# A change to a kernel

A Trainium2 kernel in Tile. Each change is traced through the code before it is run; then its result is given, and at the end why.

## The reference

~~~python
import numpy as np
import jax
import jax.numpy as jnp
def _softmax(x, axis=-1):
    return jax.nn.softmax(x, axis=axis)
def _gelu(x):
    return jax.nn.gelu(x, approximate=True)
def _silu(x):
    return jax.nn.silu(x)
def _sigmoid(x):
    return jax.nn.sigmoid(x)
def _layernorm(x, axis=-1, eps=1e-05):
    m = jnp.mean(x, axis=axis, keepdims=True)
    v = jnp.var(x, axis=axis, keepdims=True)
    return (x - m) / jnp.sqrt(v + eps)
def _scatter_add(tgt, idx, src, axis=0):
    return tgt.at[idx].add(src)
def _segment_sum(src, seg, n):
    return jax.ops.segment_sum(src, seg, n)
kernel_name = 'mk_prb_d1_jaxref_r8_6bbae1'
def setup_inputs(seed: int=0):
    np.random.seed(seed)
    _w = jnp.asarray
    def _L0_attn_setup():
        import jax, jax.numpy as jnp
        import numpy as np
        B, S, E = (4, 128, 128)
        H = 16
        D = E // H
        key = jax.random.key(seed)
        kx, kq, kk, kv, ko = jax.random.split(key, 5)
        scale = 1.0 / np.sqrt(2.0 * E)
        return {'x': jax.random.normal(kx, (B, S, E), dtype=jnp.float32), 'Wq': jax.random.normal(kq, (E, E), dtype=jnp.float32) * scale, 'Wk': jax.random.normal(kk, (E, E), dtype=jnp.float32) * scale, 'Wv': jax.random.normal(kv, (E, E), dtype=jnp.float32) * scale, 'Wo': jax.random.normal(ko, (E, E), dtype=jnp.float32) * scale}
    _L0_attn_in = _L0_attn_setup()
    def _L0_ffn_setup():
        import jax, jax.numpy as jnp
        import numpy as np
        S, B, H = (256, 1, 128)
        N_HEADS = 16
        HEAD_DIM = H // N_HEADS
        E, K, F = (8, 2, 256)
        EPS = 1e-05
        def layernorm(x, w, b):
            mu = jnp.mean(x, axis=-1, keepdims=True)
            var = jnp.mean(jnp.square(x - mu), axis=-1, keepdims=True)
            return (x - mu) * jax.lax.rsqrt(var + EPS) * w + b
        key = jax.random.key(seed)
        ks = jax.random.split(key, 8)
        std = 0.02
        return {'x': jax.random.normal(ks[0], (S, B, H), dtype=jnp.float32), 'ln1_w': jnp.ones((H,), jnp.float32), 'ln1_b': jnp.zeros((H,), jnp.float32), 'in_proj_w': jax.random.normal(ks[1], (3 * H, H), jnp.float32) * std, 'in_proj_b': jnp.zeros((3 * H,), jnp.float32), 'out_proj_w': jax.random.normal(ks[2], (H, H), jnp.float32) * std, 'out_proj_b': jnp.zeros((H,), jnp.float32), 'ln2_w': jnp.ones((H,), jnp.float32), 'ln2_b': jnp.zeros((H,), jnp.float32), 'router_w': jax.random.normal(ks[3], (E, H), jnp.float32) * std, 'w1': jax.random.normal(ks[4], (E, H, F), jnp.float32) * std, 'w2': jax.random.normal(ks[5], (E, F, H), jnp.float32) * std}
    _L0_ffn_in = _L0_ffn_setup()
    _d = {'L0_attn_x': _L0_attn_in['x'], 'L0_attn_Wq': _L0_attn_in['Wq'], 'L0_attn_Wk': _L0_attn_in['Wk'], 'L0_attn_Wv': _L0_attn_in['Wv'], 'L0_attn_Wo': _L0_attn_in['Wo'], 'L0_ffn_ln1_w': _L0_ffn_in['ln1_w'], 'L0_ffn_ln1_b': _L0_ffn_in['ln1_b'], 'L0_ffn_in_proj_w': _L0_ffn_in['in_proj_w'], 'L0_ffn_in_proj_b': _L0_ffn_in['in_proj_b'], 'L0_ffn_out_proj_w': _L0_ffn_in['out_proj_w'], 'L0_ffn_out_proj_b': _L0_ffn_in['out_proj_b'], 'L0_ffn_ln2_w': _L0_ffn_in['ln2_w'], 'L0_ffn_ln2_b': _L0_ffn_in['ln2_b'], 'L0_ffn_router_w': _L0_ffn_in['router_w'], 'L0_ffn_w1': _L0_ffn_in['w1'], 'L0_ffn_w2': _L0_ffn_in['w2']}
    _x0 = _d['L0_attn_x']
    _d['L0_attn_x'] = jax.random.normal(jax.random.fold_in(jax.random.key(seed), 1), (32, 256, 128), dtype=_x0.dtype)
    del _x0
    return _d
def reference(L0_attn_x, L0_attn_Wq, L0_attn_Wk, L0_attn_Wv, L0_attn_Wo, L0_ffn_ln1_w, L0_ffn_ln1_b, L0_ffn_in_proj_w, L0_ffn_in_proj_b, L0_ffn_out_proj_w, L0_ffn_out_proj_b, L0_ffn_ln2_w, L0_ffn_ln2_b, L0_ffn_router_w, L0_ffn_w1, L0_ffn_w2):
    def _L0_attn_ref(x, Wq, Wk, Wv, Wo):
        import jax, jax.numpy as jnp
        import numpy as np
        B, S, E = (4, 128, 128)
        H = 16
        D = E // H
        b, s, e = x.shape
        def split_heads(t):
            return t.reshape(b, s, H, D).transpose(0, 2, 1, 3)
        q = split_heads(x @ Wq)
        k = split_heads(x @ Wk)
        v = split_heads(x @ Wv)
        qc = q - q.mean(axis=-1, keepdims=True)
        kc = k - k.mean(axis=-1, keepdims=True)
        cov = jnp.einsum('bhsd,bhtd->bhst', qc, kc) / D
        q_var = jnp.var(q, axis=-1, ddof=1)
        k_var = jnp.var(k, axis=-1, ddof=1)
        var_comp = q_var[..., :, None] * k_var[..., None, :] / D
        scores = cov + var_comp
        attn = jax.nn.softmax(scores, axis=-1)
        out = jnp.einsum('bhst,bhtd->bhsd', attn, v)
        out = out.transpose(0, 2, 1, 3).reshape(b, s, e)
        return out @ Wo
    def _L0_ffn_ref(x, ln1_w, ln1_b, in_proj_w, in_proj_b, out_proj_w, out_proj_b, ln2_w, ln2_b, router_w, w1, w2):
        import jax, jax.numpy as jnp
        import numpy as np
        S, B, H = (256, 1, 128)
        N_HEADS = 16
        HEAD_DIM = H // N_HEADS
        E, K, F = (8, 2, 256)
        EPS = 1e-05
        def layernorm(x, w, b):
            mu = jnp.mean(x, axis=-1, keepdims=True)
            var = jnp.mean(jnp.square(x - mu), axis=-1, keepdims=True)
            return (x - mu) * jax.lax.rsqrt(var + EPS) * w + b
        s, b, h = x.shape
        hn = layernorm(x, ln1_w, ln1_b)
        qkv = hn @ in_proj_w.T + in_proj_b
        q, k, v = jnp.split(qkv, 3, axis=-1)
        q = q.reshape(s, b, N_HEADS, HEAD_DIM)
        k = k.reshape(s, b, N_HEADS, HEAD_DIM)
        v = v.reshape(s, b, N_HEADS, HEAD_DIM)
        scores = jnp.einsum('sbnd,tbnd->bnst', q, k) / np.sqrt(HEAD_DIM)
        causal = jnp.tril(jnp.ones((s, s), bool))
        scores = jnp.where(causal[None, None], scores, -jnp.inf)
        probs = jax.nn.softmax(scores, axis=-1)
        attn = jnp.einsum('bnst,tbnd->sbnd', probs, v).reshape(s, b, h)
        attn = attn @ out_proj_w.T + out_proj_b
        x1 = x + attn
        hn2 = layernorm(x1, ln2_w, ln2_b).reshape(s * b, h)
        logits = hn2 @ router_w.T
        rp = jax.nn.softmax(logits, axis=-1)
        topw, topi = jax.lax.top_k(rp, K)
        gates = jnp.sum(jax.nn.one_hot(topi, E, dtype=hn2.dtype) * topw[..., None], axis=1)
        hmid = jax.nn.gelu(jnp.einsum('th,ehf->tef', hn2, w1), approximate=False)
        y = jnp.einsum('tef,efh->th', hmid * gates[:, :, None], w2)
        return x1 + y.reshape(s, b, h)
    x = L0_attn_x
    xn = _layernorm(x, axis=-1)
    x = x + _L0_attn_ref(xn, L0_attn_Wq, L0_attn_Wk, L0_attn_Wv, L0_attn_Wo) + _L0_ffn_ref(xn, L0_ffn_ln1_w, L0_ffn_ln1_b, L0_ffn_in_proj_w, L0_ffn_in_proj_b, L0_ffn_out_proj_w, L0_ffn_out_proj_b, L0_ffn_ln2_w, L0_ffn_ln2_b, L0_ffn_router_w, L0_ffn_w1, L0_ffn_w2)
    return x
_drawn_inputs = setup_inputs
def setup_inputs(seed=0):
    import zlib
    import numpy as np
    out = dict(_drawn_inputs(seed))
    spreads = {'L0_ffn_ln1_w': (1.0, 0.6),
     'L0_ffn_ln1_b': (0.0, 0.8),
     'L0_ffn_in_proj_b': (0.0, 0.643),
     'L0_ffn_out_proj_b': (0.0, 0.1),
     'L0_ffn_ln2_w': (1.0, 0.6),
     'L0_ffn_ln2_b': (0.0, 0.8)}
    factors = {'L0_attn_Wq': 8.0,
     'L0_attn_Wk': 8.0,
     'L0_attn_Wv': 3.477,
     'L0_attn_Wo': 3.471,
     'L0_ffn_in_proj_w': 5.426,
     'L0_ffn_out_proj_w': 3.585,
     'L0_ffn_router_w': 8.0,
     'L0_ffn_w1': 8.0,
     'L0_ffn_w2': 8.0}
    for name, (base, spread) in spreads.items():
        noise = np.random.default_rng([zlib.crc32(name.encode()), seed]).standard_normal(out[name].shape)
        drawn = base * np.exp(spread * noise) if base else spread * noise
        out[name] = jnp.asarray(drawn.astype(out[name].dtype))
    for name, factor in factors.items():
        out[name] = (out[name] * factor).astype(out[name].dtype)
    return out
~~~

## The kernel

This version passes the check below. Parts that the changes do not touch are left out, as marked.

~~~python
import math
from contextlib import ExitStack
import numpy as np
import concourse.bass as bass
import concourse.tile as tile
from concourse import mybir
# ... lines 7 to 12 stand in the diff
AX = mybir.AxisListType
PSUM = bass.MemoryType.PSUM
P = 128
NB = 32
SEQ = 256
NH, HD = 16, 8
NE, FF = 8, 256
NCHUNK = 16
NTILE = 64
BLK = 256
NBLK = 2 * NTILE * P // BLK + NE - 1
ROW = P + 1
EPS = 1e-5
NEG = -1.0e30
C_ID = 0
C_PAD = C_ID + P
C_VAR = C_PAD + 2 * P
# ... lines 30 to 37 stand in the diff
C_BLK = C_ONES + P
C_BEFORE = C_BLK + NBLK
C_ALL = C_BEFORE + NE * NE
def constants():
    c = np.zeros((P, C_ALL), np.float32)
    c[:, C_ID:C_ID + P] = np.eye(P)
    for n in range(NH):
        g, m = n // 2 % 2, n // 4 * 2 + n % 2
        for d in range(HD):
            c[8 * n:8 * n + 8, C_PAD + g * P + 16 * m + d] -= 1.0 / HD
            c[8 * n + d, C_PAD + g * P + 16 * m + d] += 1.0
    for m in range(8):
        c[16 * m:16 * m + 8, C_VAR + 16 * m + 8] = 1.0 / (HD - 1)
        c[16 * m + 9, C_ONE9] = 1.0
# ... lines 52 to 58 stand in the diff
    c[:, C_ONES:C_ONES + P] = 1.0
    c[:, C_BLK:C_BLK + NBLK] = BLK * np.arange(NBLK)
    e = np.arange(NE)
    c[:, C_BEFORE:C_BEFORE + NE * NE] = (e[None, :] < e[:, None]).reshape(1, -1)
    return c
@with_exitstack
def block_kernel(
    ctx: ExitStack,
    tc: tile.TileContext,
    x: bass.AP,
    Wq: bass.AP,
    Wk: bass.AP,
    Wv: bass.AP,
    Wo: bass.AP,
# ... lines 73 to 81 left out
    w1: bass.AP,
    w2: bass.AP,
    consts: bass.AP,
    out: bass.AP,
):
    nc = tc.nc
    ctx.enter_context(nc.allow_non_contiguous_dma(reason="vectors over partitions"))
    xv = x.rearrange("s (i c k) e -> i c s k e", c=4, k=4)
    cp = ctx.enter_context(tc.tile_pool(name="cp", bufs=1))
    cst = cp.tile([P, C_ALL], F32, name="cst")
    nc.sync.dma_start(cst, consts)
    ident = cst[:, C_ID:C_ID + P]
    cpad = cst[:, C_PAD:C_PAD + 2 * P]
# ... lines 95 to 102 stand in the diff
    lg = cp.tile([P, NTILE, NE], F32, name="lg")
    dp = ctx.enter_context(tc.tile_pool(name="dp", bufs=1, space=bass.MemoryType.DRAM))
    resd = dp.tile([NB, SEQ, P], F32, name="resd")
    xsd = dp.tile([NBLK * BLK, ROW], F32, name="xsd")
    ysd = dp.tile([NBLK * BLK, P], F32, name="ysd")
    posd = dp.tile([NB, SEQ, 2], I32, name="posd")
    xsd_views = dram_disjoint_views(xsd, 2 * NTILE)
    rv = resd.rearrange("s (i c k) e -> i c s k e", c=4, k=4)
    vec = cp.tile([P, 7], F32, name="vec")
    for n, v in enumerate((ln1_w, ln1_b, ln2_w, ln2_b)):
        nc.gpsimd.dma_start(vec[:, n:n + 1], v.rearrange("(p o) -> p o", o=1))
    nc.gpsimd.dma_start(vec[:, 4:7], in_proj_b.rearrange("(t p) -> p t", p=P))
    l1w, l1b, l2w, l2b = (vec[:, n:n + 1] for n in range(4))
# ... lines 116 to 121 stand in the diff
    nc.vector.tensor_scalar(one9s, half, one9, None, ALU.mult)
    mhalf = cp.tile([P, 4, 1], F32, name="mhalf")
    nc.vector.memset(mhalf, -0.5)
    wv = cp.tile([P, P], F32, name="wv")
    wo = cp.tile([P, P], F32, name="wo")
    inT = cp.tile([P, 3, P], F32, name="inT")
# ... lines 128 to 133 stand in the diff
        opw = ld.tile([P, P], F32, name="opw")
        nc.scalar.dma_start(opw, out_proj_w)
        rw = ld.tile([NE, P], F32, name="rw")
        nc.scalar.dma_start(rw, router_w)
        qkw = ld.tile([P, 2, P], F32, name="qkw")
        nc.scalar.dma_start(qkw[:, 0, :], Wq)
        nc.scalar.dma_start(qkw[:, 1, :], Wk)
        nc.scalar.dma_start(wv, Wv)
        nc.scalar.dma_start(wo, Wo)
        pt = pld.tile([P, 4, P], F32, tag="pt", name="pt0")
# ... lines 144 to 151 stand in the diff
        nc.tensor.transpose(pt[:, 2, 0:NE], rw, ident[0:NE, 0:NE])
        qkT = ld.tile([P, 2, P], F32, name="qkT")
        nc.vector.tensor_copy(qkT, pt[:, 0:2, :])
        nc.vector.tensor_copy(rT, pt[:, 2, 0:NE])
        for n in range(2):
# ... lines 157 to 320 stand in the diff
    ) as b2, tc.tile_pool(name="c2", bufs=2) as c2, tc.tile_pool(
        name="psc", bufs=3, space=PSUM
    ) as psc, tc.tile_pool(name="pav", bufs=1, space=PSUM) as pav, tc.tile_pool(
        name="pb", bufs=1, space=PSUM
    ) as pb:
        NV = 3
        vaugs = []
        for n in range(NV):
            va = b1.tile([P, 2, NH, 32], F32, tag=f"va{n}", name=f"va{n}")
            nc.gpsimd.memset(va, 0.0)
            for h in range(2):
                nc.gpsimd.memset(
                    va.rearrange("p i (m h) d -> p (i m) h d", h=2)[:, :, h, 16 + h:17 + h], 1.0
                )
            vaugs.append(va)
        mts = []
        for n in range(2):
            mt = b1.tile([P, 2, P], F32, tag=f"mt{n}", name=f"mt{n}")
            nc.gpsimd.memset(mt, 0.0)
            mts.append(mt)
        NU = 2 * NB
        xs, ot, qas, kas, pps, sqs, exs, pos, oas, res = {}, {}, {}, {}, {}, {}, {}, {}, {}, {}
        def gather(s):
            xs[s] = b2.tile([P, SEQ], F32, tag="xs", name=f"xs{s}", bufs=3)
            nc.gpsimd.tensor_copy(xs[s].rearrange("p (i c k) -> p i c k", c=4, k=4), xs_all[:, :, :, :, s])
            res[s] = b2.tile([P, 2, P], F32, tag="res", name=f"res{s}", bufs=NB // 2 + 4)
            nc.sync.dma_start(res[s], resd[s].rearrange("(i t) e -> t i e", t=P))
        def values(s):
            pv = pb.tile([P, 2, P], F32, tag="pb", name=f"bv{s}")
            for ti in range(2):
                nc.tensor.matmul(pv[:, ti, :], xs[s][:, ti * P:(ti + 1) * P], wv, start=True, stop=True)
            vo = vaugs[s % NV].rearrange("p i (m h) d -> p (i m) h d", h=2)
            pi = pv.rearrange("p i (m h d) -> p (i m) h d", h=2, d=HD)
            for h in range(2):
                nc.scalar.copy(vo[:, :, h, 8 * h:8 * h + 8], pi[:, :, h])
        def project(u):
            s, g = divmod(u, 2)
            pps[u] = pp = pb.tile([P, 2, SEQ], F32, tag="pb", name=f"pp{u}")
# ... lines 359 to 362 left out
        def variances(u):
            pp = pps[u]
            nc.tensor.matmul(pp, cvar, sqs.pop(u), start=False, stop=True, skip_group_check=True)
            qas[u] = qa = b2.tile([P, SEQ], F32, tag="qa", name=f"qa{u}", bufs=4)
            nc.scalar.copy(qa, pp[:, 0, :])
        def keys(u):
            pp = pps.pop(u)[:, 1, :]
            kas[u] = ka = b2.tile([P, 2, SEQ], F32, tag="ka", name=f"ka{u}", bufs=4)
            nc.vector.tensor_scalar(ka[:, 0, :], pp, one9, half[:, 0:1], ALU.add, ALU.mult)
            nc.scalar.activation(ka[:, 1, :], pp, AF.Identity, bias=one9s[:, 1:2], scale=half[:, 1:2])
        def scores(t):
            sm, sT = [], []
            for x in range(2):
                if 0 <= t + LEAD + x < 8 * NU:
                    y = t + LEAD + x
                    sm.append((y, psc.tile([P, 2, SEQ], F32, tag="sm", name=f"sm{y}")))
                if 0 <= t + x < 8 * NU:
                    y = t + x
                    sT.append((y, psc.tile([P, 2, SEQ], F32, tag="sT", name=f"sT{y}")))
            for i in range(2):
                for y, sc in sm:
                    u, h, r = y // 8, y // 4 % 2, 32 * (y % 4)
                    nc.tensor.matmul(
                        sc[:, i, :], qas[u][r:r + 32, i * P:(i + 1) * P], kas[u][r:r + 32, h, :],
                        start=True, stop=True,
                    )
                for y, sc in sT:
                    u, h, r = y // 8, y // 4 % 2, 32 * (y % 4)
                    nc.tensor.matmul(
                        sc[:, i, :], kas[u][r:r + 32, h, i * P:(i + 1) * P], qas[u][r:r + 32, :],
                        start=True, stop=True,
                    )
            for y, sc in sm:
                o = 32 * (y % 4) + 16 * (y // 4 % 2) + 9
                nc.vector.tensor_reduce(mts[y // 8 % 2][:, :, o:o + 1], sc, AX.X, ALU.max, negate=True)
            for y, sc in sT:
                exs[y] = b2.tile([P, 2, SEQ], F32, tag="ex", name=f"ex{y}", bufs=10)
                nc.scalar.activation(exs[y], sc, AF.Exp, scale=1.0 / HD)
        def lessen(u):
            pm_ = pb.tile([P, 2, P], F32, tag="pb", name=f"pm{u}")
            for si in range(2):
                nc.tensor.transpose(pm_[:, si, :], mts[u % 2][:, si, :], ident)
            nc.vector.tensor_tensor(qas[u], qas[u], pm_.rearrange("p i s -> p (i s)"), ALU.add)
        def weigh(u, h):
            s, g = divmod(u, 2)
            if h == 0:
                pos[u] = pav.tile([P, SEQ], F32, tag="pav", name=f"pav{u}")
            for ti in range(2):
                for j in range(4):
                    nc.tensor.matmul(
                        pos[u][32 * j:32 * j + 32, :],
                        vaugs[s % NV][:, ti, 4 * j + 2 * g + h, :],
                        exs[8 * u + 4 * h + j][:, ti, :],
                        start=(h == 0 and ti == 0),
                        stop=(h == 1 and ti == 1),
                    )
            if h == 1:
                oas[u] = b2.tile([P, SEQ], F32, tag="oa", name=f"oa{u}")
                nc.scalar.copy(oas[u], pos.pop(u))
        def divide(u):
            s, g = divmod(u, 2)
            pt = pav.tile([P, 2, P], F32, tag="pav", name=f"pt{u}")
            oa = oas.pop(u)
            for si in range(2):
                nc.tensor.transpose(pt[:, si, :], oa[:, si * P:(si + 1) * P], ident)
            ptv = pt.rearrange("p i (j r) -> p (i j) r", r=32)
            den = b2.tile([P, 8, 2], F32, tag="den", name=f"den{u}")
            nc.vector.reciprocal(den, ptv[:, :, 16:18])
            if g == 0:
                ot[s] = b2.tile([P, 2, P], F32, tag="ot", name=f"ot{s}")
            nc.vector.tensor_tensor(
                ot[s].rearrange("p i (j g h d) -> p (i j) g h d", g=2, h=2, d=HD)[:, :, g],
                ptv[:, :, 0:16].rearrange("p a (h d) -> p a h d", d=HD),
                den.unsqueeze(3).to_broadcast([P, 8, 2, HD]),
                ALU.mult,
            )
        def turn(s):
            pt = pb.tile([P, 2, P], F32, tag="pb", name=f"po{s}")
            o = ot.pop(s)
            for si in range(2):
                nc.tensor.transpose(pt[:, si, :], o[:, si, :], ident)
            oT = b2.tile([P, SEQ], F32, tag="oT", name=f"boT{s}")
            nc.vector.tensor_copy(oT, pt.rearrange("p i s -> p (i s)"))
            return oT
        def close(s, oT):
            py = pb.tile([P, 2, P], F32, tag="pb", name=f"py{s}")
            for i in range(2):
                nc.tensor.matmul(py[:, i, :], oT[:, i * P:(i + 1) * P], wo, start=True, stop=True)
            nc.vector.tensor_tensor(res[s], res[s], py, ALU.add)
# ... lines 452 to 456 left out
        io = iota.unsqueeze(1).to_broadcast(all8)
        def over8(ap):
            return ap.to_broadcast(all8)
        def first_max(src, m, oh):
            t = gt["t"]
            yield nc.vector.tensor_reduce(m, src, AX.X, ALU.max)
            yield nc.vector.tensor_tensor(t, src, over8(m), ALU.is_equal)
            yield nc.vector.tensor_tensor(t, t, io, ALU.mult)
            yield nc.vector.tensor_reduce(gt["m"], t, AX.X, ALU.min)
            yield nc.vector.tensor_tensor(oh, io, over8(gt["m"]), ALU.is_equal)
        def route():
# ... lines 468 to 471 left out
            yield nc.vector.tensor_reduce(m, lg, AX.X, ALU.max)
            yield nc.vector.tensor_tensor(lg, lg, over8(m), ALU.subtract)
            yield nc.scalar.activation(lg, lg, AF.Exp)
            yield nc.vector.tensor_reduce(m, lg, AX.X, ALU.add)
            yield nc.vector.reciprocal(m, m)
            yield nc.vector.tensor_tensor(lg, lg, over8(m), ALU.mult)
            yield from first_max(lg, g1, oh1)
            yield nc.vector.scalar_tensor_tensor(lg, oh1, -2.0, lg, ALU.mult, ALU.add)
            yield from first_max(lg, g2, oh2)
            a, b = r_tile("cnt0", NTILE, NE), r_tile("cnt1", NTILE, NE)
            yield nc.vector.tensor_tensor(a, oh1, oh2, ALU.add)
            d = 1
            while d < NTILE:
                yield nc.vector.tensor_tensor(b[:, d:], a[:, d:], a[:, 0:NTILE - d], ALU.add)
# ... lines 486 to 489 left out
            nc.tensor.matmul(pc[:, 0, :], cst[:, C_TRI:C_TRI + P], a[:, NTILE - 1, :], start=True, stop=True)
            nc.tensor.matmul(pc[:, 1, :], cst[:, C_ONES:C_ONES + P], a[:, NTILE - 1, :], start=True, stop=True)
            n8 = r_tile("n8", 2, NE)
            yield nc.vector.tensor_copy(n8, pc)
            cmp1 = r_tile("cmp1", NE, NBLK)
            blks = cst[:, C_BLK:C_BLK + NBLK]
            yield nc.vector.tensor_tensor(
                cmp1,
                n8[:, 1, :].unsqueeze(2).to_broadcast([P, NE, NBLK]),
                blks.unsqueeze(1).to_broadcast([P, NE, NBLK]),
# ... lines 500 to 502 left out
            yield nc.vector.tensor_reduce(nb, cmp1, AX.X, ALU.add)
            yield nc.vector.tensor_scalar(nb, nb, float(BLK), None, ALU.mult)
            cmp2 = r_tile("cmp2", NE, NE)
            before = cst[:, C_BEFORE:C_BEFORE + NE * NE].rearrange("p (a b) -> p a b", b=NE)
            yield nc.vector.tensor_tensor(
                cmp2, before, nb.rearrange("p e o -> p o e").to_broadcast([P, NE, NE]), ALU.mult
            )
            base = r_tile("base", NE, 1)
            yield nc.vector.tensor_reduce(base, cmp2, AX.X, ALU.add)
            yield nc.vector.tensor_tensor(nb, base, nb, ALU.add)
            yield nc.vector.tensor_tensor(
                cmp1.rearrange("p e n -> p (e n)").rearrange("p (n e) -> p n e", e=NE),
                blks.unsqueeze(2).to_broadcast([P, NBLK, NE]),
                nb.rearrange("p e o -> p o e").to_broadcast([P, NBLK, NE]),
                ALU.is_ge,
            )
            eb = r_tile("eb", NBLK, 1)
            yield nc.vector.tensor_reduce(
                eb, cmp1.rearrange("p e n -> p (e n)").rearrange("p (n e) -> p n e", e=NE), AX.X, ALU.add
            )
            ebi = r_tile("ebi", NBLK, 1, dt=I32)
            yield nc.vector.tensor_scalar(ebi, eb, float(NE - 1), None, ALU.min)
            yield nc.vector.tensor_tensor(
                n8[:, 0, :], n8[:, 0, :], base.rearrange("p e o -> p (e o)"), ALU.add
            )
            yield nc.vector.tensor_scalar(n8[:, 0, :], n8[:, 0, :], -1.0, None, ALU.add)
            yield nc.vector.tensor_tensor(a, a, n8[:, 0:1, :].to_broadcast(all8), ALU.add)
            posi = r_tile("posi", NTILE, 2, dt=I32)
            for n, oh in enumerate((oh1, oh2)):
                yield nc.vector.tensor_tensor(oh, oh, a, ALU.mult)
                yield nc.vector.tensor_reduce(m, oh, AX.X, ALU.add)
# ... lines 534 to 544 left out
            for n in range(2):
                yield nc.gpsimd.tensor_copy(zx[:, :, P:ROW], gt[f"g{n + 1}"])
                for k in range(NTILE):
                    yield nc.gpsimd.indirect_dma_start(
                        xsd_views[n * NTILE + k],
                        bass.IndirectOffsetOnAxis(ap=posi[:, k, n:n + 1], axis=0),
                        zx[:, k, :],
                        None,
                    )
        xb, wb, hb, yb = {}, {}, {}, {}
        def fetch(n):
            xb[n] = c2.tile([P, 2, ROW], F32, tag="xb", name=f"xb{n}", bufs=5)
            nc.sync.dma_start(xb[n], xsd[n * BLK:(n + 1) * BLK].rearrange("(p j) w -> p j w", j=2))
            e = nc.sync.value_load(gt["ebi"][0:1, n, :], min_val=0, max_val=NE - 1)
            w1b = c2.tile([P, FF], F32, tag="w1b", name=f"w1b{n}", bufs=5)
            w2b = c2.tile([P, 2, P], F32, tag="w2b", name=f"w2b{n}", bufs=5)
# ... lines 561 to 563 left out
        def enter(n):
            px = psc.tile([P, 2, P], F32, tag="sT", name=f"px{n}")
            for j in range(2):
                nc.tensor.transpose(px[:, j, :], xb[n][:, j, 0:P], ident)
            hb[n] = c2.tile([P, BLK], F32, tag="xT", name=f"xT{n}")
            nc.scalar.activation(
                hb[n], px.rearrange("p j t -> p (j t)"), AF.Identity, bias=l2b, scale=l2w
            )
        def hidden(n):
            ph = psc.tile([P, 2, BLK], F32, tag="sm", name=f"ph{n}")
            xT = hb.pop(n)
            for f in range(2):
                nc.tensor.matmul(ph[:, f, :], wb[n][0][:, f * P:(f + 1) * P], xT, start=True, stop=True)
            yb[n] = c2.tile([P, 2, BLK], F32, tag="ge", name=f"ge{n}")
            nc.scalar.activation(yb[n], ph, AF.Gelu)
        def leave(n):
            pe = psc.tile([P, 2, P], F32, tag="sT", name=f"pe{n}")
            ge, w2b = yb.pop(n), wb.pop(n)[1]
# ... lines 582 to 586 left out
            ye = c2.tile([P, 2, P], F32, tag="ye", name=f"ye{n}", bufs=3)
            x = xb.pop(n)
            nc.vector.tensor_tensor(ye, pe, x[:, :, P:ROW].to_broadcast([P, 2, P]), ALU.mult)
            nc.sync.dma_start(ysd[n * BLK:(n + 1) * BLK].rearrange("(p j) h -> p j h", j=2), ye)
        def experts():
            for n in range(4):
                fetch(n)
            for n in range(-2, NBLK):
                if n >= 0 and n + 4 < NBLK:
                    fetch(n + 4)
                if n + 2 < NBLK:
                    enter(n + 2)
                if 0 <= n + 1 < NBLK:
# ... lines 600 to 602 left out
        def combine(ss):
            for n in range(2):
                for s in ss:
                    for ti in range(2):
                        yield nc.gpsimd.indirect_dma_start(
# ... lines 608 to 611 left out
                            compute_op=ALU.add,
                        )
            for s in ss:
                nc.sync.dma_start(out[s].rearrange("(i t) e -> t i e", t=P), res.pop(s))
        LEAD = 14
        oTs = {}
        todo = []
        done = 0
        def some(n):
            while n > 0 and todo:
                if next(todo[0], None) is None:
                    todo.pop(0)
                else:
                    n -= 1
        with tc.manual_schedule():
# ... lines 627 to 679 left out
def kernel(**inputs):
# ... lines 681 to 684 left out
    for name, a in [*((n, inputs[n]) for n in _INS), ("consts", constants())]:
        a = np.ascontiguousarray(a)
        arrays[f"in_{name}_dram"] = a
        args.append(nc.dram_tensor(f"in_{name}_dram", a.shape, mybir.dt.from_np(a.dtype), kind="ExternalInput").ap())
    args.append(nc.dram_tensor("out_0_dram", (NB, SEQ, P), F32, kind="ExternalOutput").ap())
# ... lines 690 to 693 left out
~~~

## The check

Each version is built for the chip and then run in the instruction-level simulator with its race detector on. The run must end, and the outputs must be finite and agree with the reference within bounds. A version can fail by a data race, a semaphore race, a deadlock, NaN or inf, wrong values, a read of memory that it has not written, or a refusal by the build. The simulator fills memory that was never written with NaN and refuses most reads of bytes that still belong to an earlier tile. Tile gives a tile its slot at its first write; tiles of one tag take their slots in the order in which the code first writes them, while other ready work may be reordered; a deadlock over slots is found when the kernel is built.

## Change 1, to the kernel above

~~~diff
--- before.py
+++ after.py
@@ -7,6 +7,7 @@
 from concourse._compat import with_exitstack
 from concourse.ap import dram_disjoint_views
 F32 = mybir.dt.float32
+BF16 = mybir.dt.bfloat16
 I32 = mybir.dt.int32
 AF = mybir.ActivationFunctionType
 ALU = mybir.AluOpType
@@ -30,8 +31,7 @@
 C_ONE9 = C_VAR + P
 C_HALF = C_ONE9 + 1
 C_M4 = C_HALF + 2
-C_MV = C_M4 + 4
-C_CAUSAL = C_MV + P
+C_CAUSAL = C_M4 + 4
 C_IOTA = C_CAUSAL + 32
 C_TRI = C_IOTA + NE
 C_ONES = C_TRI + P
@@ -52,7 +52,6 @@
     p = np.arange(P)
     c[p, C_HALF + (p // 16) % 2] = 1.0
     c[p, C_M4 + (p // 8) % 4] = 1.0
-    c[:, C_MV:C_MV + P] = (p[:, None] // 32) == ((p[None, :] // 8) % 4)
     c[:, C_CAUSAL:C_CAUSAL + 32] = np.where(np.arange(32)[None, :] <= (p % 32)[:, None], 0.0, NEG)
     c[:, C_IOTA:C_IOTA + NE] = np.arange(NE) - NE
     c[:, C_TRI:C_TRI + P] = p[:, None] < p[None, :]
@@ -95,8 +94,6 @@
     cvar = cst[:, C_VAR:C_VAR + P]
     one9 = cst[:, C_ONE9:C_ONE9 + 1]
     half = cst[:, C_HALF:C_HALF + 2]
-    maskv = cst[:, C_MV:C_MV + P]
-    causal = cst[:, C_CAUSAL:C_CAUSAL + 32]
     iota = cst[:, C_IOTA:C_IOTA + NE]
     xnT = cp.tile([P, NCHUNK, 512], F32, name="xnT")
     zx = cp.tile([P, NTILE, ROW], F32, name="zx")
@@ -116,6 +113,10 @@
     bq, bk, bv = (vec[:, n:n + 1] for n in range(4, 7))
     bout = cp.tile([P, P], F32, name="bout")
     nc.gpsimd.dma_start(bout, out_proj_b.partition_broadcast(P))
+    identb = cp.tile([P, P], BF16, name="identb")
+    nc.vector.tensor_copy(identb, ident)
+    causalb = cp.tile([P, 32], BF16, name="causalb")
+    nc.vector.tensor_copy(causalb, cst[:, C_CAUSAL:C_CAUSAL + 32])
     bk4 = cp.tile([P, 4], F32, name="bk4")
     nc.vector.tensor_scalar(bk4, cst[:, C_M4:C_M4 + 4], bk, None, ALU.mult)
     one9s = cp.tile([P, 2], F32, name="one9s")
@@ -128,6 +129,15 @@
     outT = cp.tile([P, P], F32, name="outT")
     rT = cp.tile([P, NE], F32, name="rT")
     wqk = cp.tile([P, 2, 2, P], F32, name="wqk")
+    axs = ExitStack()
+    ax = axs.enter_context(tc.tile_pool(name="ax", bufs=7))
+    def load(i):
+        xt = ax.tile([P, 4, P], F32, tag="xt", name=f"xt{i}")
+        for c in range(4):
+            nc.sync.dma_start(xt[32 * c:32 * c + 32], xv[i, c])
+        return xt
+    AHEAD = 5
+    xts = {i: load(i) for i in range(AHEAD)}
     with tc.tile_pool(name="ld", bufs=1) as ld, tc.tile_pool(name="pld", bufs=2, space=PSUM) as pld:
         ipw = ld.tile([P, 3, P], F32, name="ipw")
         nc.scalar.dma_start(ipw, in_proj_w.rearrange("(t p) e -> p t e", p=P))
@@ -144,8 +154,17 @@
         for n in range(3):
             nc.tensor.transpose(pt[:, n, :], ipw[:, n, :], ident)
         nc.tensor.transpose(pt[:, 3, :], opw, ident)
-        nc.vector.tensor_copy(inT, pt[:, 0:3, :])
+        nc.vector.tensor_copy(inT[:, 0:2, :], pt[:, 0:2, :])
+        nc.vector.tensor_copy(
+            inT[:, 2, :].rearrange("p (j g d) -> p j g d", j=4, g=4),
+            pt[:, 2, :].rearrange("p (g j d) -> p j g d", j=4, g=4),
+        )
         nc.vector.tensor_copy(outT, pt[:, 3, :])
+        bvs = ld.tile([P, P], F32, name="bvs")
+        nc.vector.tensor_copy(bvs, bv.to_broadcast([P, P]))
+        pbo = pld.tile([P, P], F32, tag="pt", name="pbo")
+        nc.tensor.matmul(pbo, bvs, outT, start=True, stop=True)
+        nc.vector.tensor_tensor(bout, bout, pbo, ALU.add)
         pt = pld.tile([P, 4, P], F32, tag="pt", name="pt1")
         nc.tensor.transpose(pt[:, 0, :], qkw[:, 0, :], ident)
         nc.tensor.transpose(pt[:, 1, :], qkw[:, 1, :], ident)
@@ -157,164 +176,229 @@
             pw = pld.tile([P, 2 * P], F32, tag="pt", name=f"pw{n}")
             nc.tensor.matmul(pw, qkT[:, n, :], cpad, start=True, stop=True)
             nc.vector.tensor_copy(wqk[:, n].rearrange("p g m -> p (g m)"), pw)
-    def norm_stats(pool, src, tag, i):
-        st = pool.tile([P, 4, 6], F32, tag="st", name=f"st{tag}{i}")
-        mv = pool.tile([P, 4, 2], F32, tag="mv", name=f"mv{tag}{i}")
-        for k in range(4):
-            nc.vector.bn_stats(st[:, k, :], src[:, k, :])
-            nc.vector.bn_aggr(mv[:, k, :], st[:, k, :])
-        rs = pool.tile([P, 4, 1], F32, tag="rs", name=f"rs{tag}{i}")
-        nc.gpsimd.tensor_scalar(rs, mv[:, :, 1:2], EPS, None, ALU.add)
-        nc.gpsimd.tensor_tensor(rs, rs, mhalf, ALU.pow)
-        return mv, rs
-    def normalise(dst, src, mv, rs):
-        for k in range(4):
-            nc.vector.tensor_scalar(
-                dst[:, k, :], src[:, k, :], mv[:, k, 0:1], rs[:, k, :], ALU.subtract, ALU.mult
-            )
-    with tc.tile_pool(name="a2", bufs=2) as a2, tc.tile_pool(
+    with tc.tile_pool(name="a1", bufs=1) as a1, tc.tile_pool(name="a2", bufs=2) as a2, tc.tile_pool(
         name="pm", bufs=4, space=PSUM
-    ) as pm, tc.tile_pool(name="psc", bufs=2, space=PSUM) as psc:
+    ) as pm, tc.tile_pool(name="psc", bufs=1, space=PSUM) as psc:
+        kbs, vs, vbs = [], [], []
+        for n in range(3):
+            if n < 2:
+                v = a1.tile([P, 4, 4, 4, HD + 1], F32, tag=f"v{n}", name=f"v{n}")
+                nc.gpsimd.memset(v.rearrange("p k j g d -> p (k j g) d")[:, :, HD:HD + 1], 1.0)
+                vs.append(v)
+            vb = a1.tile([P, 4, 4, 4, 4 * (HD + 1)], F32, tag=f"vb{n}", name=f"vb{n}")
+            nc.gpsimd.memset(vb, 0.0)
+            vbs.append(vb)
+        NZ = 43
+        zero = a1.tile([P, 1, NBLK * BLK * ROW // P // NZ], F32, tag="zero", name="zero")
+        nc.gpsimd.memset(zero, 0.0)
+        nc.sync.dma_start(
+            xsd.rearrange("(p r) w -> p (r w)", p=P).rearrange("p (n w) -> p n w", n=NZ),
+            zero.to_broadcast([P, NZ, NBLK * BLK * ROW // P // NZ]),
+        )
+        rss, r2s, mvs, xns, zns, xbs, hTs, qTs, kbt, scs, prs, pTs, pps, os, oTs, x1s = ({} for _ in range(16))
+        def stats(src, tag, i):
+            st = a2.tile([P, 4, 6], F32, tag="st", name=f"st{tag}{i}")
+            mv = a2.tile([P, 4, 2], F32, tag=f"mv{tag}", name=f"mv{tag}{i}")
+            for k in range(4):
+                nc.vector.bn_stats(st[:, k, :], src[:, k, :])
+                nc.vector.bn_aggr(mv[:, k, :], st[:, k, :])
+            rs = a2.tile([P, 4, 1], F32, tag=f"rs{tag}", name=f"rs{tag}{i}")
+            nc.gpsimd.tensor_scalar(rs, mv[:, :, 1:2], EPS, None, ALU.add)
+            nc.gpsimd.tensor_tensor(rs, rs, mhalf, ALU.pow)
+            return mv, rs
+        def norms(i):
+            xt = xts[i]
+            mv, rs = stats(xt, "a", i)
+            r2 = a2.tile([P, 4, 1], F32, tag="r2", name=f"r2{i}")
+            nc.gpsimd.tensor_tensor(r2, rs, rs, ALU.mult)
+            nc.gpsimd.tensor_tensor(r2, r2, mv[:, :, 1:2], ALU.mult)
+            nc.gpsimd.tensor_scalar(r2, r2, EPS, None, ALU.add)
+            nc.gpsimd.tensor_tensor(r2, r2, mhalf, ALU.pow)
+            xn = a2.tile([P, 4, P], F32, tag="xn", name=f"xn{i}")
+            for k in range(4):
+                nc.vector.tensor_scalar(
+                    xn[:, k, :], xt[:, k, :], mv[:, k, 0:1], rs[:, k, :], ALU.subtract, ALU.mult
+                )
+            zn = a2.tile([P, 4, P], F32, tag="zn", name=f"zn{i}")
+            nc.gpsimd.tensor_tensor(zn, xn, r2.to_broadcast([P, 4, P]), ALU.mult)
+            xb = a2.tile([P, 4, P], F32, tag="xb", name=f"xb{i}", bufs=5)
+            nc.gpsimd.tensor_tensor(xb, xn, bout.unsqueeze(1).to_broadcast([P, 4, P]), ALU.add)
+            xns[i], zns[i], xbs[i] = xn, zn, xb
         def transposed(src, tag, i):
             pt = pm.tile([P, 4, P], F32, tag="pm", name=f"pt{tag}{i}")
             for k in range(4):
                 nc.tensor.transpose(pt[:, k, :], src[:, k, :], ident)
             return pt.rearrange("p k t -> p (k t)")
-        def load(i):
-            xt = a2.tile([P, 4, P], F32, tag="xt", name=f"xt{i}", bufs=3)
-            for c in range(4):
-                nc.sync.dma_start(xt[32 * c:32 * c + 32], xv[i, c])
-            return xt
-        def front(i, xt):
-            mv, rs = norm_stats(a2, xt, "a", i)
-            xn = a2.tile([P, 4, P], F32, tag="xn", name=f"xn{i}")
-            normalise(xn, xt, mv, rs)
-            nc.scalar.copy(xnT[:, i, :], transposed(xn, "a", i))
-            mv, rs = norm_stats(a2, xn, "b", i)
-            zn = a2.tile([P, 4, P], F32, tag="zn", name=f"zn{i}", bufs=1)
-            normalise(zn, xn, mv, rs)
-            hT = a2.tile([P, 512], F32, tag="hT", name=f"hT{i}", bufs=1)
-            nc.scalar.activation(hT, transposed(zn, "b", i), AF.Identity, bias=l1b, scale=l1w)
-            nc.gpsimd.tensor_tensor(xn, xn, bout.unsqueeze(1).to_broadcast([P, 4, P]), ALU.add)
-            pq = pm.tile([P, 512], F32, tag="pm", name=f"pq{i}")
-            nc.tensor.matmul(pq, inT[:, 0, :], hT, start=True, stop=True)
-            qT = a2.tile([P, 512], F32, tag="qT", name=f"qT{i}")
-            nc.scalar.activation(qT, pq, AF.Identity, bias=bq, scale=1.0)
+        def turn_in(i):
+            nc.scalar.copy(xnT[:, i, :], transposed(xns.pop(i), "a", i))
+            hTs[i] = a2.tile([P, 512], F32, tag="hT", name=f"hT{i}")
+            nc.scalar.activation(hTs[i], transposed(zns.pop(i), "b", i), AF.Identity, bias=l1b, scale=l1w)
+        def project_in(i):
+            hT = hTs.pop(i)
             pk = pm.tile([P, 512], F32, tag="pm", name=f"pk{i}")
             nc.tensor.matmul(pk, inT[:, 1, :], hT, start=True, stop=True)
-            kb = a2.tile([P, 4, 512], F32, tag="kb", name=f"kb{i}")
+            kb = kbt[i] = a2.tile([P, 4, 512], F32, tag="kb", name=f"kb{i}")
             for j in range(4):
                 m = cst[:, C_M4 + j:C_M4 + j + 1]
                 if j % 2:
                     nc.scalar.activation(kb[:, j, :], pk, AF.Identity, bias=bk4[:, j:j + 1], scale=m)
                 else:
                     nc.vector.tensor_scalar(kb[:, j, :], pk, bk, m, ALU.add, ALU.mult)
-            vb = a2.tile([P, 4, 4, P], F32, tag="vb", name=f"vb{i}")
+            pq = pm.tile([P, 512], F32, tag="pm", name=f"pq{i}")
+            nc.tensor.matmul(pq, inT[:, 0, :], hT, start=True, stop=True)
+            qTs[i] = a2.tile([P, 512], F32, tag="qT", name=f"qT{i}")
+            nc.scalar.activation(qTs[i], pq, AF.Identity, bias=bq, scale=1.0)
+            pv = pm.tile([P, 4, P], F32, tag="pm", name=f"pv{i}")
             for k in range(4):
-                pv = pm.tile([P, 4, P], F32, tag="pm", name=f"pv{i}_{k}")
-                hr = a2.tile([P, 4, 4, 32], F32, tag="hr", name=f"hr{i}_{k}")
-                nc.scalar.copy(
-                    hr,
-                    hT[:, k * P:(k + 1) * P]
-                    .rearrange("p (c t) -> p c t", t=32)
-                    .unsqueeze(2)
-                    .to_broadcast([P, 4, 4, 32]),
+                nc.tensor.matmul(pv[:, k, :], hT[:, k * P:(k + 1) * P], inT[:, 2, :], start=True, stop=True)
+            v, vb = vs[i % 2], vbs[i % 3]
+            nc.scalar.copy(
+                v.rearrange("p k j g d -> p (k j g) d")[:, :, 0:HD],
+                pv.rearrange("p k (a d) -> p (k a) d", d=HD),
+            )
+            vf = v.rearrange("p k j g d -> p k j (g d)")
+            for c in range(4):
+                for j in range(4):
+                    nc.sync.dma_start(
+                        vb[32 * j:32 * j + 32, :, c, j, :], vf[32 * c:32 * c + 32, :, j, :]
+                    )
+        def scores(i):
+            qT, kb = qTs.pop(i), kbt.pop(i)
+            sc = scs[i] = [psc.tile([P, 4, P], F32, tag=f"sc{g}", name=f"sc{i}_{g}") for g in range(4)]
+            for g in range(4):
+                nc.tensor.matmul(
+                    sc[g].rearrange("p k (j t) -> p (k j) t", t=32),
+                    identb,
+                    causalb.unsqueeze(1).to_broadcast([P, 16, 32]),
+                    start=True,
+                    stop=True,
                 )
-                for c in range(4):
-                    nc.tensor.matmul(
-                        pv[:, c, :],
-                        hr[:, c].rearrange("p j t -> p (j t)"),
-                        inT[:, 2, :],
-                        start=True,
-                        stop=True,
-                    )
-                nc.vector.tensor_tensor(
-                    vb[:, k], pv, maskv.unsqueeze(1).to_broadcast([P, 4, P]), ALU.mult
-                )
-            return xn, qT, kb, vb
-        def attention(i, qT, kb, vb):
-            po = pm.tile([P, 4, P], F32, tag="pm", name=f"po{i}")
-            for gp in range(2):
-                sc = psc.tile([P, 2, 4, P], F32, tag="sc", name=f"sc{i}_{gp}")
-                for k in range(4):
-                    for gi in range(2):
-                        r = 32 * (2 * gp + gi)
+            for k in range(4):
+                for g in range(4):
+                    r = 32 * g
+                    for c in range(4):
+                        o = k * P + 32 * c
+                        nc.tensor.matmul(
+                            sc[g][32 * c:32 * c + 32, k, :],
+                            qT[r:r + 32, o:o + 32],
+                            kb[r:r + 32, :, o:o + 32],
+                            start=False,
+                            stop=True,
+                            skip_group_check=True,
+                        )
+            prs[i] = [a2.tile([P, 2, 16, 32], F32, tag=f"pr{h}", name=f"pr{i}_{h}") for h in range(2)]
+        def exponents(i, g):
+            s = scs[i][g].rearrange("p k (j t) -> p (k j) t", t=32)
+            pr = prs[i][g // 2]
+            mx = a2.tile([P, 16, 1], F32, tag="mx", name=f"mx{i}_{g}")
+            nc.vector.tensor_reduce(mx, s, AX.X, ALU.max)
+            nc.vector.tensor_tensor(pr[:, g % 2], s, mx.to_broadcast([P, 16, 32]), ALU.subtract)
+            if g % 2:
+                nc.scalar.activation(pr, pr, AF.Exp, scale=1.0 / math.sqrt(HD))
+        def turn_weights(i, g):
+            pT = a2.tile([P, 512], F32, tag="pT", name=f"pT{i}_{g}", bufs=5)
+            pr = prs[i][g // 2][:, g % 2].rearrange("p (k j) t -> p k (j t)", k=4)
+            nc.scalar.copy(pT, transposed(pr, f"p{g}_", i))
+            pTs[i, g] = pT
+        def weigh(i):
+            vb = vbs[i % 3].rearrange("p k c j (g d) -> p k c g j d", g=4)
+            pps[i] = []
+            for h in range(2):
+                po = pm.tile([P, 2, 4, 4, HD + 1], F32, tag="pm", name=f"po{i}_{h}")
+                pps[i].append(po)
+                for k in range(2):
+                    for g in range(4):
                         for c in range(4):
-                            o = k * P + 32 * c
+                            o = (2 * h + k) * P + 32 * c
                             nc.tensor.matmul(
-                                sc[32 * c:32 * c + 32, gi, k, :],
-                                qT[r:r + 32, o:o + 32],
-                                kb[r:r + 32, :, o:o + 32],
+                                po[32 * c:32 * c + 32, k, g],
+                                pTs[i, g][:, o:o + 32],
+                                vb[:, 2 * h + k, c, g],
                                 start=True,
                                 stop=True,
                             )
-                s1 = a2.tile([P, 32, 32], F32, tag="s1", name=f"s1{i}_{gp}")
-                nc.vector.tensor_tensor(
-                    s1,
-                    sc.rearrange("p g k (j t) -> p (g k j) t", t=32),
-                    causal.unsqueeze(1).to_broadcast([P, 32, 32]),
-                    ALU.add,
-                )
-                mx = a2.tile([P, 32, 1], F32, tag="mx", name=f"mx{i}_{gp}")
-                nc.vector.tensor_reduce(mx, s1, AX.X, ALU.max)
-                nc.vector.tensor_tensor(s1, s1, mx.to_broadcast([P, 32, 32]), ALU.subtract)
-                pr = a2.tile([P, 32, 32], F32, tag="pr", name=f"pr{i}_{gp}")
-                nc.scalar.activation(pr, s1, AF.Exp, scale=1.0 / math.sqrt(HD))
-                sm = a2.tile([P, 32, 1], F32, tag="sm", name=f"sm{i}_{gp}")
-                nc.vector.tensor_reduce(sm, pr, AX.X, ALU.add)
-                nc.vector.reciprocal(sm, sm)
-                nc.vector.tensor_tensor(pr, pr, sm.to_broadcast([P, 32, 32]), ALU.mult)
-                prf = pr.rearrange("p (g k j) t -> p g k (j t)", g=2, k=4)
-                for gi in range(2):
-                    g = 2 * gp + gi
-                    pT = a2.tile([P, 512], F32, tag="pT", name=f"pT{i}_{g}")
-                    nc.scalar.copy(pT, transposed(prf[:, gi], f"p{g}_", i))
-                    for k in range(4):
-                        for c in range(4):
-                            o = k * P + 32 * c
-                            nc.tensor.matmul(
-                                po[32 * g:32 * g + 32, k, 32 * c:32 * c + 32],
-                                vb[:, k, c, 32 * g:32 * g + 32],
-                                pT[:, o:o + 32],
-                                start=True,
-                                stop=True,
-                            )
-            oT = a2.tile([P, 4, P], F32, tag="oT", name=f"oT{i}", bufs=1)
-            nc.vector.tensor_scalar(oT, po, bv, None, ALU.add)
-            return oT
-        def back(i, xt, xn, oT):
+            for g in range(4):
+                del pTs[i, g]
+        def divide(i):
+            o = os[i] = a2.tile([P, 4, P], F32, tag="o", name=f"o{i}")
+            ov = o.rearrange("p (h k) (a d) -> p h (k a) d", h=2, d=HD)
+            for h, po in enumerate(pps.pop(i)):
+                pf = po.rearrange("p k g j d -> p (k g j) d")
+                den = a2.tile([P, 32, 1], F32, tag="den", name=f"aden{i}_{h}")
+                nc.vector.reciprocal(den, pf[:, :, HD:HD + 1])
+                nc.vector.tensor_tensor(ov[:, h], pf[:, :, 0:HD], den.to_broadcast([P, 32, HD]), ALU.mult)
+        def turn_out(i):
+            oTs[i] = a2.tile([P, 512], F32, tag="oT", name=f"oT{i}", bufs=1)
+            nc.scalar.copy(oTs[i], transposed(os.pop(i), "o", i))
+        def project_out(i):
+            oT = oTs.pop(i)
             px = pm.tile([P, 4, P], F32, tag="pm", name=f"px{i}")
             for k in range(4):
-                nc.tensor.matmul(px[:, k, :], oT[:, k, :], outT, start=True, stop=True)
-            x1 = a2.tile([P, 4, P], F32, tag="x1", name=f"x1{i}")
-            nc.vector.tensor_tensor(x1, px, xn, ALU.add)
+                nc.tensor.matmul(px[:, k, :], oT[:, k * P:(k + 1) * P], outT, start=True, stop=True)
+            x1 = x1s[i] = a2.tile([P, 4, P], F32, tag="x1", name=f"x1{i}")
+            nc.vector.tensor_tensor(x1, px, xbs.pop(i), ALU.add)
+            mvs[i], rss[i] = stats(x1, "c", i)
+            xt = xts.pop(i)
             nc.gpsimd.tensor_tensor(xt, xt, x1, ALU.add)
             for c in range(4):
                 nc.sync.dma_start(rv[i, c], xt[32 * c:32 * c + 32])
-            mv, rs = norm_stats(a2, x1, "c", i)
-            z = zx[:, 4 * i:4 * i + 4, 0:P]
-            normalise(z, x1, mv, rs)
+        def normalise(i):
+            x1, mv, rs = x1s.pop(i), mvs.pop(i), rss.pop(i)
+            for k in range(4):
+                nc.vector.tensor_scalar(
+                    zx[:, 4 * i + k, 0:P], x1[:, k, :], mv[:, k, 0:1], rs[:, k, :], ALU.subtract, ALU.mult
+                )
+        def turn_normed(i):
             h2 = a2.tile([P, 512], F32, tag="h2", name=f"h2{i}")
-            nc.scalar.activation(h2, transposed(z, "c", i), AF.Identity, bias=l2b, scale=l2w)
+            nc.scalar.activation(
+                h2, transposed(zx[:, 4 * i:4 * i + 4, 0:P], "c", i), AF.Identity, bias=l2b, scale=l2w
+            )
+            return h2
+        def logits(i, h2):
             pl = pm.tile([P, 4, NE], F32, tag="pm", name=f"pl{i}")
             for k in range(4):
                 nc.tensor.matmul(pl[:, k, :], h2[:, k * P:(k + 1) * P], rT, start=True, stop=True)
             nc.vector.tensor_copy(lg[:, 4 * i:4 * i + 4, :], pl)
-        xts = {0: load(0), 1: load(1)}
-        made = {0: front(0, xts[0])}
-        zero = a2.tile([P, NBLK * BLK * ROW // P // 6], F32, tag="zero", name="zero", bufs=1)
-        nc.gpsimd.memset(zero, 0.0)
-        xsz = xsd.rearrange("(p n r) w -> n p (r w)", p=P, n=1)[0].rearrange("p (n w) -> n p w", n=6)
-        for n in range(6):
-            nc.gpsimd.dma_start(xsz[n], zero)
-        for i in range(NCHUNK):
-            if i + 1 < NCHUNK:
-                made[i + 1] = front(i + 1, xts[i + 1])
-            xn, qT, kb, vb = made.pop(i)
-            oT = attention(i, qT, kb, vb)
-            back(i, xts.pop(i), xn, oT)
-            if i + 2 < NCHUNK:
-                xts[i + 2] = load(i + 2)
+        def chunk(i):
+            return 0 <= i < NCHUNK
+        with tc.manual_schedule():
+            for i in range(-3, NCHUNK + 2):
+                if chunk(i + 2):
+                    turn_in(i + 2)
+                if chunk(i - 1):
+                    turn_out(i - 1)
+                if chunk(i):
+                    turn_weights(i, 0)
+                    turn_weights(i, 1)
+                if chunk(i + 2):
+                    project_in(i + 2)
+                if chunk(i - 1):
+                    project_out(i - 1)
+                if chunk(i):
+                    turn_weights(i, 2)
+                    turn_weights(i, 3)
+                if chunk(i + 3):
+                    norms(i + 3)
+                if chunk(i + AHEAD):
+                    if i + AHEAD not in xts:
+                        xts[i + AHEAD] = load(i + AHEAD)
+                if chunk(i - 1):
+                    normalise(i - 1)
+                if chunk(i + 1):
+                    scores(i + 1)
+                h2 = turn_normed(i - 2) if chunk(i - 2) else None
+                if chunk(i + 1):
+                    for g in range(3):
+                        exponents(i + 1, g)
+                if chunk(i):
+                    weigh(i)
+                    divide(i)
+                if chunk(i + 1):
+                    exponents(i + 1, 3)
+                    del scs[i + 1]
+                if h2 is not None:
+                    logits(i - 2, h2)
+    axs.close()
     xs_all = xnT.rearrange("p i (k c s) -> p i c k s", k=4, c=4)
     with tc.tile_pool(name="r1", bufs=1) as r1, tc.tile_pool(name="b1", bufs=1) as b1, tc.tile_pool(
         name="b2", bufs=2
~~~

### Trace

1. The diff in order.
   - BF16 is added. `C_MV` goes, and with it `maskv` and `causal`.
   - `identb` and `causalb` (bf16) are new in `cp`.
   - Pool `ax` (7 `xt` slots) is opened on an ExitStack, with five loads ahead.
   - The V columns of `inT` are permuted, and `bv` is folded into `bout` through `pbo`.
   - Pool `a1` is new: `v0..1`, `vb0..2`, `zero`. PSUM is `pm` with 4 slots and `psc` with tags `sc0..3`, one slot each.
   - The zero fill of `xsd` becomes one sync DMA.
   - The first phase becomes staged functions under `manual_schedule`. The mask becomes a matmul, and V is spread by DMAs.

2. Constants. `C_CAUSAL = C_M4 + 4` keeps the later offsets contiguous. `C_ALL` is 519+32+8+128+128+71+64 = 950 columns. The host array and the kernel share these names, so no index shifts apart. `causalb` reads columns 519 to 550 after the `cst` DMA.

3. Is the mask matmul legal and right? Both operands are bf16 in SBUF. The output is [128,16,32] = 512 fp32, one 2 KiB bank. `identb.T @ causalb` gives 0 or about -1e30, finite in bf16. It has `start=True` and covers the whole bank, so the bits are set on all its columns and quadrants. The 16 score matmuls per `g` use `start=False`; each (c,k) block is added to exactly once. The Trainium skill's PSUM page says a matmul without `first_mm` adds where the bit is set. Masked entries stay near -1e30, and exp gives 0.

4. Can the mask matmul collide with a row tile in the same bank? The PSUM page warns about writes from different row tiles of one tiling mode. The mask uses K=128 and so all row groups, while bank `sc[g]` then receives only row tile 32g. No two distinct 32-row tiles write one bank. A full-array matmul shares its row groups with the tile that follows, and matmuls complete in program order. The mixture is new, so some risk stays, but the stated condition is not met.

5. PSUM space: 4 `pm` + 4 `sc` banks = 8. `sc` is at most 2 KiB; `po` is 2·4·4·9·4 = 1152 bytes.

6. SBUF in bytes, padded to 32.
   - `cp`: 3808+32768+33024+2048+32+512+256+64+96+1024+1536+512+32+2048 = 77760.
   - `ax`: 7·2048 = 14336.
   - `a1`: 2·2304 + 3·9216 + 1728 = 33984.
   - `a2`: `xn` 4096, `zn` 4096, `xb` 10240, `hT` 4096, `kb` 16384, `qT` 4096, `pr` 16384, `pT` 10240, `o` 4096, `oT` 2048, `x1` 4096, `h2` 4096, giving 83968. The small tiles add 896: 84864.
   - Sum: 210944, against about 208 KiB. It fits by about 1,900 bytes.

7. Zero fill. 71·256 rows are 142 per partition; 142·129 = 18318 = 43·426. The source [P,1,426] repeats 43 times, and a DMA source may repeat. The destination names each element once. The memset precedes it on a tracked tile, and the scatter still goes to views of the same tile `xsd`.

8. V layout. The source `(g j d)` goes to `(j g d)`, so `pv` columns are (j,g,d), matching `v[p,k,j,g,0:8]`; column 8 is the ones memset, never overwritten. The DMA puts `vf[32c:32c+32, :, j, :]` into `vb[32j:32j+32, :, c, j, :]`, both [32,4,36]. Partition steps lie in dim 0 only. Other j blocks keep the zero memset. `pT` has partition 32j+t and column k·128+32c+s. So `po[32c+s,k,g,j,:]` sums over t of head 4g+j alone, and its ninth column is the sum of weights. The order (k g j) equals head order, so `ov[:, h]` is right for `outT`.

9. `weigh` has many `start=True` groups in one bank. Each is a single matmul onto its own columns, and clearing bits leaves data alone. Nothing accumulates later.

10. Bias fold: `pbo[m,e]` = sum over k of `bv[k]·outT[k,e]`. The softmax weights sum to 1, so it equals the old addition before projection. `pbo` takes the second `pt` slot, and `pt1` reuses that of `pt0`, whose copies are issued by then.

11. Second norm: the mean of `xn` is 0 and its variance is `rs²·var`, so `r2 = (rs²·var + EPS)^-0.5` matches to rounding. `xb = xn + bout` leaves `xn` intact for `turn_in`.

12. Pipeline. i=-3: `norms(0)`. i=-2: `turn_in(0)`, `project_in(0)`, `norms(1)`. i=-1: `turn_in(1)`, `project_in(1)`, `scores(0)`, `exponents(0,·)`. i=0: the weights of 0 are turned, `scores(1)`, `weigh(0)`, `divide(0)`. i=1: `turn_out(0)`, `project_out(0)`, `normalise(0)`. i=2: `turn_normed(0)`, `logits(0)`. i=17 ends with `logits(15)`. Every dictionary entry is made before it is used.

13. Slots at a middle trip, i=5.
   - `xt`: 4..9 live; `project_out(4)` frees 4, then 10 is loaded: 6 of 7.
   - `qT`, `kb`: 6 and 7, since 5 was read in the previous trip: 2 of 2.
   - `pr`: 5 is turned before 6 is written; 2 suffice.
   - `sc0..3`: chunk 5's exponents ended in trip 4, before `scores(6)`.
   - `pT`: four, plus one for the next trip; the following write waits for `weigh(5)`, already issued.
   - `xb`: at most 4 of 5. `oT` has 1 slot, read by `project_out` before the next `turn_out`.
   - `vbs[7%3]` was last read by `weigh(4)` in trip 4; `vs[1]` waits for the spreading DMAs of chunk 5.

14. Could `pm` close a cycle with program order fixed? The longest holders are `po{i}_0` and `po{i}_1`, read by `divide` before `logits` writes `pl`. `pk`, `pq` and `pv` each have their readers issued at once. Every slot wait points backwards. The sync queue holds `vb` DMAs, then stores, then loads, all waiting on earlier instructions.

15. Removed names and lifetimes. `load`, `scores`, `weigh` and `divide` are rebound only after the first phase has called them. `axs.close()` follows the inner pools, so the order is last-in first-out. Repeated tile names such as `px0` exist already in the passing code, so the new `xb0` pair adds no new kind. GpSimd operands (`rs`, `r2`, `mhalf`, `zn`, `xb`, `xt`, `x1`) are all in SBUF.

16. Forecast: no fault is found. The riskiest new access is the full-array mask matmul followed by row-tile matmuls with `start=False` in the same bank; `start=True` over all 512 columns and in-order matmuls close it. Next comes the SBUF margin of about 1,900 bytes. The version should pass.

Verdict before the run: it passes the check (chance of passing: 82 in 100).

### Result

The version passed the check. It also gave the right result on a Trainium2 chip.

## Why change 1 passed

A near version gave wrong values:

~~~text
output 0 (32, 256, 128): relative error 5.746e-01 (under 2e-2 is asked for); farthest at (7, 204, 44): 22.617286682128906 for -22.69078826904297
~~~

From that version to this one:

~~~diff
--- before.py
+++ after.py
@@ -181,16 +181,19 @@
     ) as pm, tc.tile_pool(name="psc", bufs=1, space=PSUM) as psc:
         kbs, vs, vbs = [], [], []
-        for n in range(2):
-            v = a1.tile([P, 4, 4, 4, HD + 1], F32, tag=f"v{n}", name=f"v{n}")
-            nc.gpsimd.memset(v.rearrange("p k j g d -> p (k j g) d")[:, :, HD:HD + 1], 1.0)
-            vs.append(v)
+        for n in range(3):
+            if n < 2:
+                v = a1.tile([P, 4, 4, 4, HD + 1], F32, tag=f"v{n}", name=f"v{n}")
+                nc.gpsimd.memset(v.rearrange("p k j g d -> p (k j g) d")[:, :, HD:HD + 1], 1.0)
+                vs.append(v)
             vb = a1.tile([P, 4, 4, 4, 4 * (HD + 1)], F32, tag=f"vb{n}", name=f"vb{n}")
             nc.gpsimd.memset(vb, 0.0)
             vbs.append(vb)
-        zero = a1.tile([P, NBLK * BLK * ROW // P // 6], F32, tag="zero", name="zero")
+        NZ = 43
+        zero = a1.tile([P, 1, NBLK * BLK * ROW // P // NZ], F32, tag="zero", name="zero")
         nc.gpsimd.memset(zero, 0.0)
-        xsz = xsd.rearrange("(p n r) w -> n p (r w)", p=P, n=1)[0].rearrange("p (n w) -> n p w", n=6)
-        for n in range(6):
-            nc.gpsimd.dma_start(xsz[n], zero)
+        nc.sync.dma_start(
+            xsd.rearrange("(p r) w -> p (r w)", p=P).rearrange("p (n w) -> p n w", n=NZ),
+            zero.to_broadcast([P, NZ, NBLK * BLK * ROW // P // NZ]),
+        )
         rss, r2s, mvs, xns, zns, xbs, hTs, qTs, kbt, scs, prs, pTs, pps, os, oTs, x1s = ({} for _ in range(16))
         def stats(src, tag, i):
@@ -249,5 +252,5 @@
             for k in range(4):
                 nc.tensor.matmul(pv[:, k, :], hT[:, k * P:(k + 1) * P], inT[:, 2, :], start=True, stop=True)
-            v, vb = vs[i % 2], vbs[i % 2]
+            v, vb = vs[i % 2], vbs[i % 3]
             nc.scalar.copy(
                 v.rearrange("p k j g d -> p (k j g) d")[:, :, 0:HD],
@@ -299,5 +302,5 @@
             pTs[i, g] = pT
         def weigh(i):
-            vb = vbs[i % 2].rearrange("p k c j (g d) -> p k c g j d", g=4)
+            vb = vbs[i % 3].rearrange("p k c j (g d) -> p k c g j d", g=4)
             pps[i] = []
             for h in range(2):
~~~

The easiest place to break is the V buffer's lifetime. Trip `i` calls `project_in(i + 2)`, which fills `vb` by DMAs, before `weigh(i)` reads `vb` for chunk `i`. So the chunks `i`, `i + 1` and `i + 2` are all needed at once. The passing code has three persistent tiles and uses `vbs[i % 3]` in both functions. In trip 5, chunk 7 goes to `vbs[1]`, last read by `weigh(4)`, while chunk 5 stays in `vbs[2]`.

The near version has two tiles and `vbs[i % 2]`. There, chunk 7 overwrites `vbs[1]` before `weigh(5)` reads it, so chunk 5's weights meet chunk 7's V. Only `weigh(14)` and `weigh(15)` escape, since no chunk 16 or 17 follows. Every access is ordered in the order written, so the result is finite: relative error 5.746e-01. Its farthest point is at row 204, which lies in chunk 12 of 16-row chunks, among the overwritten ones.

The deciding rule comes from the code: a persistent tile indexed by hand keeps only its latest contents, and dependency tracking keeps the written order, not the intended one. The same diff reshapes the zero fill, but both forms write all 18318 elements per partition, so that does not explain the values. Neither edit was run alone, so the attribution rests on the index trace.

The trace in hindsight. The forecast was right. Step 13 decided it: "`vbs[7%3]` was last read by `weigh(4)` in trip 4" recounts correctly, with 7 % 3 = 4 % 3 = 1. It did not state that two tiles would fail, and step 16 ranked the mask matmul and the SBUF margin as the main risks instead. Step 15 is false in "`load`, `scores`, `weigh` and `divide` are rebound": the printed later code redefines `scores`, `weigh` and `divide`, but not `load`. The 210944-byte total recounts correctly, and the margin is about 1,900 bytes. The pass on the chip settles the doubt of step 4 for this kernel: a full-array mask matmul followed by row-tile matmuls in one bank gave the right result there.

To carry over. When a pipeline is restaged around persistent tiles indexed by a modulus, count the chunks written before the oldest is last read, in the order of calls within one trip; with fewer tiles than that, the values are wrong although every access is ordered.
